# Prologue reordering: value projection split in two around the first head-pair scores, Q/K operand products moved behind the projections, and output-operand cuts moved into the head loop

A Trainium2 kernel in raw Bass, reviewed for correctness before it was run.

## The reference

~~~python
import numpy as np
import jax
import jax.numpy as jnp
def _softmax(x, axis=-1):
    return jax.nn.softmax(x, axis=axis)
def _gelu(x):
    return jax.nn.gelu(x, approximate=True)
def _silu(x):
    return jax.nn.silu(x)
def _sigmoid(x):
    return jax.nn.sigmoid(x)
def _layernorm(x, axis=-1, eps=1e-05):
    m = jnp.mean(x, axis=axis, keepdims=True)
    v = jnp.var(x, axis=axis, keepdims=True)
    return (x - m) / jnp.sqrt(v + eps)
def _scatter_add(tgt, idx, src, axis=0):
    return tgt.at[idx].add(src)
def _segment_sum(src, seg, n):
    return jax.ops.segment_sum(src, seg, n)
kernel_name = 'mk_xattn_seq_d2_seqx_r4_9209bc'
def setup_inputs(seed: int=0):
    np.random.seed(seed)
    _w = jnp.asarray
    def _rec_inputs():
        import jax
        import jax.numpy as jnp
        _rk = jax.random.key(seed)
        x = 7.22e-05 + 1 * jax.random.normal(jax.random.fold_in(_rk, 1), (32, 256, 256), jnp.float32)
        _lenS = 256 - jax.random.randint(jax.random.fold_in(_rk, 7), (32,), 0, max(1, 256 // 4) + 1, jnp.int32)
        _lenS2 = 256 - jax.random.randint(jax.random.fold_in(_rk, 8), (32,), 0, max(1, 256 // 4) + 1, jnp.int32)
        _ctx_1024P = jax.random.normal(jax.random.fold_in(_rk, 11), (32, 16, 256), jnp.float32)
        _ctx_1024c = jax.random.dirichlet(jax.random.fold_in(_rk, 511), 0.3 * jnp.ones((16,), jnp.float32), (32, 256))
        _ctx_1024t = jnp.einsum('bsk,bkd->bsd', _ctx_1024c, _ctx_1024P)
        _ctx_1024t = _ctx_1024t * jax.lax.rsqrt(jnp.mean(jnp.square(_ctx_1024t)) + 1e-12) * 0.953939
        ctx_1024 = 4.13588e-05 + 0.999923 * (_ctx_1024t + 0.3 * jax.random.normal(jax.random.fold_in(_rk, 611), (32, 256, 256), jnp.float32))
        return (x, ctx_1024)
    x, ctx_1024 = _rec_inputs()
    def _L0_xattn_setup():
        import jax, jax.numpy as jnp
        import numpy as np
        NH = 16
        key = jax.random.key(seed)
        ks = jax.random.split(key, 5)
        B, N, D = (4, 512, 256)
        return {'tgt': jax.random.normal(ks[0], (B, N, D), dtype=jnp.float32), 'memory': jax.random.normal(ks[1], (B, N, D), dtype=jnp.float32), 'Wq': jax.random.normal(ks[2], (D, D), dtype=jnp.float32) * (1.0 / np.sqrt(D)), 'Wk': jax.random.normal(ks[3], (D, D), dtype=jnp.float32) * (1.0 / np.sqrt(D)), 'Wv': jax.random.normal(ks[4], (D, D), dtype=jnp.float32) * (1.0 / np.sqrt(D))}
    _L0_xattn_all = _L0_xattn_setup()
    _L0_xattn_in = {k: v for k, v in _L0_xattn_all.items() if k in ('Wq', 'Wk', 'Wv')}
    del _L0_xattn_all
    def _L1_xattn_setup():
        import jax, jax.numpy as jnp
        import numpy as np
        EMBED_DIM = 256
        LN_EPS = 1e-05
        def _layernorm(x, w, b):
            m = jnp.mean(x, axis=-1, keepdims=True)
            v = jnp.mean(jnp.square(x - m), axis=-1, keepdims=True)
            return (x - m) * jax.lax.rsqrt(v + LN_EPS) * w + b
        def _attention(q, k, v, scale):
            scores = jnp.einsum('bqd,bkd->bqk', q, k) * scale
            probs = jax.nn.softmax(scores, axis=-1)
            return jnp.einsum('bqk,bkd->bqd', probs, v)
        key = jax.random.key(seed)
        ks = jax.random.split(key, 16)
        B, SQ, SK, D, H = (8, 577, 13271, EMBED_DIM, 4)
        return {'input_features': jax.random.normal(ks[0], (B, SK, D), jnp.float32), 'query_feature': jax.random.normal(ks[1], (B, SQ, D), jnp.float32), 'norm1_w': jax.random.uniform(ks[2], (D,), jnp.float32, 0.5, 1.5), 'norm1_b': jax.random.normal(ks[3], (D,), jnp.float32) * 0.1, 'norm2_w': jax.random.uniform(ks[4], (D,), jnp.float32, 0.5, 1.5), 'norm2_b': jax.random.normal(ks[5], (D,), jnp.float32) * 0.1, 'norm3_w': jax.random.uniform(ks[6], (D,), jnp.float32, 0.5, 1.5), 'norm3_b': jax.random.normal(ks[7], (D,), jnp.float32) * 0.1, 'gamma1': jax.random.uniform(ks[8], (D,), jnp.float32, 0.5, 1.5), 'gamma2': jax.random.uniform(ks[9], (D,), jnp.float32, 0.5, 1.5), 'fc1_w': jax.random.normal(ks[10], (H, D), jnp.float32) * (1.0 / np.sqrt(D)), 'fc1_b': jax.random.normal(ks[11], (H,), jnp.float32) * 0.01, 'fc2_w': jax.random.normal(ks[12], (D, H), jnp.float32) * (1.0 / np.sqrt(H)), 'fc2_b': jax.random.normal(ks[13], (D,), jnp.float32) * 0.01}
    _L1_xattn_all = _L1_xattn_setup()
    _L1_xattn_in = {k: v for k, v in _L1_xattn_all.items() if k in ('norm1_w', 'norm1_b', 'norm2_w', 'norm2_b', 'norm3_w', 'norm3_b', 'gamma1', 'gamma2', 'fc1_w', 'fc1_b', 'fc2_w', 'fc2_b')}
    del _L1_xattn_all
    return {'x': x, 'ctx_1024': ctx_1024, 'L0_xattn_Wq': _L0_xattn_in['Wq'], 'L0_xattn_Wk': _L0_xattn_in['Wk'], 'L0_xattn_Wv': _L0_xattn_in['Wv'], 'L1_xattn_norm1_w': _L1_xattn_in['norm1_w'], 'L1_xattn_norm1_b': _L1_xattn_in['norm1_b'], 'L1_xattn_norm2_w': _L1_xattn_in['norm2_w'], 'L1_xattn_norm2_b': _L1_xattn_in['norm2_b'], 'L1_xattn_norm3_w': _L1_xattn_in['norm3_w'], 'L1_xattn_norm3_b': _L1_xattn_in['norm3_b'], 'L1_xattn_gamma1': _L1_xattn_in['gamma1'], 'L1_xattn_gamma2': _L1_xattn_in['gamma2'], 'L1_xattn_fc1_w': _L1_xattn_in['fc1_w'], 'L1_xattn_fc1_b': _L1_xattn_in['fc1_b'], 'L1_xattn_fc2_w': _L1_xattn_in['fc2_w'], 'L1_xattn_fc2_b': _L1_xattn_in['fc2_b']}
def reference(x, ctx_1024, L0_xattn_Wq, L0_xattn_Wk, L0_xattn_Wv, L1_xattn_norm1_w, L1_xattn_norm1_b, L1_xattn_norm2_w, L1_xattn_norm2_b, L1_xattn_norm3_w, L1_xattn_norm3_b, L1_xattn_gamma1, L1_xattn_gamma2, L1_xattn_fc1_w, L1_xattn_fc1_b, L1_xattn_fc2_w, L1_xattn_fc2_b):
    import jax
    import jax.numpy as jnp
    def _L0_xattn_ref(tgt, memory, Wq, Wk, Wv):
        import jax, jax.numpy as jnp
        import numpy as np
        NH = 16
        B, N, D = tgt.shape
        dk = D // NH
        scale = 1.0 / np.sqrt(dk)
        q = (tgt @ Wq.T).reshape(B, N, NH, dk).transpose(0, 2, 1, 3)
        k = (memory @ Wk.T).reshape(B, N, NH, dk).transpose(0, 2, 1, 3)
        v = (memory @ Wv.T).reshape(B, N, NH, dk).transpose(0, 2, 1, 3)
        scores = jnp.einsum('bhqd,bhkd->bhqk', q, k) * scale
        probs = jax.nn.softmax(scores, axis=-1)
        att = jnp.einsum('bhqk,bhkd->bhqd', probs, v)
        att = att.transpose(0, 2, 1, 3).reshape(B, N, D)
        tgt2 = att[0]
        return tgt + tgt2
    def _L1_xattn_ref(input_features, query_feature, norm1_w, norm1_b, norm2_w, norm2_b, norm3_w, norm3_b, gamma1, gamma2, fc1_w, fc1_b, fc2_w, fc2_b):
        import jax, jax.numpy as jnp
        import numpy as np
        EMBED_DIM = 256
        LN_EPS = 1e-05
        def _layernorm(x, w, b):
            m = jnp.mean(x, axis=-1, keepdims=True)
            v = jnp.mean(jnp.square(x - m), axis=-1, keepdims=True)
            return (x - m) * jax.lax.rsqrt(v + LN_EPS) * w + b
        def _attention(q, k, v, scale):
            scores = jnp.einsum('bqd,bkd->bqk', q, k) * scale
            probs = jax.nn.softmax(scores, axis=-1)
            return jnp.einsum('bqk,bkd->bqd', probs, v)
        scale = EMBED_DIM ** (-0.5)
        norm_X = _layernorm(input_features, norm1_w, norm1_b)
        norm_F_L = _layernorm(query_feature, norm2_w, norm2_b)
        attended = _attention(norm_F_L, norm_X, norm_X, scale)
        h = jax.nn.gelu(attended @ fc1_w.T + fc1_b, approximate=False)
        cross_attended = h @ fc2_w.T + fc2_b
        norm_cross = _layernorm(cross_attended, norm3_w, norm3_b)
        self_attended = _attention(norm_cross, norm_cross, norm_cross, scale)
        skip_connect = cross_attended + gamma1 * self_attended
        return norm_F_L + gamma2 * skip_connect
    x = _L0_xattn_ref(x, ctx_1024, L0_xattn_Wq, L0_xattn_Wk, L0_xattn_Wv)
    x = _L1_xattn_ref(ctx_1024, x, L1_xattn_norm1_w, L1_xattn_norm1_b, L1_xattn_norm2_w, L1_xattn_norm2_b, L1_xattn_norm3_w, L1_xattn_norm3_b, L1_xattn_gamma1, L1_xattn_gamma2, L1_xattn_fc1_w, L1_xattn_fc1_b, L1_xattn_fc2_w, L1_xattn_fc2_b)
    return x
_drawn_inputs = setup_inputs
def setup_inputs(seed=0):
    import zlib
    import numpy as np
    out = dict(_drawn_inputs(seed))
    spreads = {}
    factors = {'L1_xattn_fc1_b': 4.736}
    for name, (base, spread) in spreads.items():
        noise = np.random.default_rng([zlib.crc32(name.encode()), seed]).standard_normal(out[name].shape)
        drawn = base * np.exp(spread * noise) if base else spread * noise
        out[name] = jnp.asarray(drawn.astype(out[name].dtype))
    for name, factor in factors.items():
        out[name] = (out[name] * factor).astype(out[name].dtype)
    return out
~~~

## The kernel before

This version passed the check below.

Parts that the change does not touch are left out, as marked.

~~~python
from contextlib import ExitStack
import concourse.bass as bass
from concourse import mybir
F32 = mybir.dt.float32
BF16 = mybir.dt.bfloat16
I32 = mybir.dt.int32
ALU = mybir.AluOpType
ACT = mybir.ActivationFunctionType
AX = mybir.AxisListType
P = 128
B = 32
N = 256
D = 256
NT = N // P
DC = D // P
TILES = B * NT
NH = 16
DK = D // NH
H = 4
U = H + 2
EPS = 1e-5
VW = 32
SCALE1 = float(D) ** -0.5
RSQRT_SEED = float(0x5F3759DF)
NEWTON = 3
SLOTS = 8
TBANK = (3, 4, 2)
GROUP = TILES // 2
LATE = {26: (0,), 29: (1,), 30: (2,), 31: (3,), 32: (4,), 33: (5,)}
NEXT = {0: (0,), 2: (1,), 3: (2, 3), 4: (4,), 5: (5,)}
SBANK1 = (0, 1, 5)
SLOTS_L = ((0, 1, 3), (3, 1, 2), (5, 1, 1))
SLOTS_R = ((0, 3, 2), (1, 3, 2), (2, 1, 1))
QUADS = B // 4
SLOT = 64
SU = 6 * U
CO = 2 * H + 2
SC = 6 * CO
HP = [(8 * o + 2 * i + e, 8 * o + 2 * i + e + 2) for o in range(2) for e in range(2) for i in (0, 2)]
NHP = len(HP)
COLS = {}
# ... lines 42 to 46 left out
NPAR = _n
def build(nc, x, ctx, x0t, c0t, wqt, wkt, wvt, params, out):
    stack = ExitStack()
    def sb(name, shape, dt=F32):
        return stack.enter_context(nc.sbuf_tensor(name, shape, dt))
    def sem(name):
        return stack.enter_context(nc.semaphore(name))
    psum = stack.enter_context(nc.psum_tensor("psum", [P, 8 * 512], F32))
# ... lines 55 to 60 left out
    sel = sb("sel", [2 * VW, NT * P], BF16)
    meanw = sb("meanw", [P, P])
    scalew = sb("scalew", [P, P])
    x0T, c0T = sb("x0T", [P, DC, N]), sb("c0T", [P, DC, N])
    wqT, wkT, wvT = (sb(n, [P, DC, D]) for n in ("wqT", "wkT", "wvT"))
# ... lines 66 to 78 left out
    XT = sb("XT", [P, 4, DC, 2 * N])
    Fall = sb("Fall", [P, B, DC, N])
    nmax = sb("nmax", [P, 2, NT])
    E = sb("E", [P, 2, NT * N])
    PT = sb("PT", [P, 8, NT * N])
# ... lines 84 to 86 left out
    OA = sb("OA", [P, QUADS, NT, 4, H + 1])
    a5c = sb("a5c", [P, DC, H + 1])
    MT = sb("MT", [P, DC, U])
    prodQ = sb("prodQ", [P, DC, (H + 1) ** 2])
    prodK = sb("prodK", [P, DC, U * U])
    Q = sb("Q", [P, (H + 1) ** 2])
    K = sb("K", [P, U * U])
# ... lines 94 to 106 left out
    cutR = wkT[:, :, :].rearrange("p c d -> p (c d)")[:, 0:TILES * U].rearrange("p (t k) -> p t k", k=U)
    sU = sb("sU", [P, 2, TILES, SLOT], BF16)
    sC = sb("sC", [P, TILES, SLOT], BF16)
    co = sb("co", [P, TILES, CO])
    Rt = sb("Rt", [P, DC, CO])
    Rcut = sb("Rcut", [P, DC, CO])
    stR = sb("stR", [P, DC, 2, SLOT], BF16)
    RT = sb("RT", [P, DC * P], BF16)
    sT = sb("sT", [P, 2, 2 * NT * P], BF16)
# ... lines 116 to 120 left out
    OB = sb("OB", [P, TILES, U])
# ... lines 122 to 124 left out
    def c_(name, i=None, w=None):
        a, b = COLS[name]
        return par[:, a:b] if i is None else par[:, a + i:a + i + 1]
    par_in, q_in, k_in, v_in = sem("par_in"), sem("q_in"), sem("k_in"), sem("v_in")
    consts = sem("consts")
    q_mm, k_mm, v_mm = sem("q_mm"), sem("k_mm"), sem("v_mm")
    qT_ok, kT_ok, v1_ok = sem("qT_ok"), sem("kT_ok"), sem("v1_ok")
    s0_mm, max0_ok, exp0_ok = sem("s0_mm"), sem("max0_ok"), sem("exp0_ok")
# ... lines 133 to 144 left out
    oq_mm, oTq_ok, ob_mm, o_saved = sem("oq_mm"), sem("oTq_ok"), sem("ob_mm"), sem("o_saved")
    alg = sem("alg")
    mean_mm, qk_mm, gelu_ok = sem("mean_mm"), sem("qk_mm"), sem("gelu_ok")
    r_mm, rt_ok, zero_ok = sem("r_mm"), sem("rt_ok"), sem("zero_ok")
    st_mm, right_ok = sem("st_mm"), sem("right_ok")
    sT_ok = [sem("sT_even"), sem("sT_odd")]
# ... lines 151 to 159 left out
    PAIRS = B // 2
    EARLY = 3
    LEAD = 1
    def halves(v):
        return v.rearrange("p (t d) -> p t d", t=NT)
    def stat(pair, side, m, t, k):
        return bn[:, pair % 4, side, m, 3 * t + k:3 * t + k + 1]
    def root_of(pair, side, m, t):
        return rstd[:, pair % 4, side, NT * m + t:NT * m + t + 1]
    ALG = {}
    def slots(to, w, place):
# ... lines 171 to 176 left out
    SBANK = ((bank[3], bank[4]), (bank[2], bank[7]))
# ... lines 178 to 181 left out
    TURNS = [(p, 0) for p in range(EARLY)] + [(p, 1) for p in range(EARLY)] \
        + [(p, side) for p in range(EARLY, PAIRS) for side in range(2)]
    def turns_to(p, side):
        return 2 * TURNS.index((p, side)) + 2
    def members(g):
        return slice(GROUP * g, GROUP * (g + 1))
# ... lines 188 to 192 left out
    def _(sp):
        sp.dma_start(par[:, :], params).then_inc(par_in, 16)
        for dst, src, arrived in ((x0T, x0t, q_in), (wqT, wqt, q_in), (c0T, c0t, k_in), (wkT, wkt, k_in),
                                  (wvT, wvt, v_in)):
            sp.dma_start(dst[:, :, :], src).then_inc(arrived, 16)
        for p in range(PAIRS):
            if p >= SLOTS // 2:
                sp.wait_ge(t_mm, turns_to(p - SLOTS // 2, 1))
            for src, dst, arrived in ((c_d, cN, c_in), (x_d, xN, x_in)):
                for b in (2 * p, 2 * p + 1):
                    sp.dma_start(dst[:, b % SLOTS, :], src[b, :, :]).then_inc(arrived[b % SLOTS], 16)
        for b in range(B):
            sp.wait_ge(fin_ok, b // 2 + 1)
# ... lines 206 to 208 left out
    def _(dve):
        count = [0]
        def link(ins, name=None):
            ins.then_inc(alg, 1)
            count[0] += 1
            dve.wait_ge(alg, count[0])
            if name:
                ALG[name] = count[0]
        def left_cuts(v, left, to, w):
            link(dve.tensor_copy(slots(to, w, SLOTS_L[0]), repeated(v, 3)))
            link(dve.tensor_tensor(left, v, to[:, :, 0:w], ALU.subtract))
            link(dve.tensor_copy(slots(to, w, SLOTS_L[1]), repeated(left, 2)))
            link(dve.tensor_tensor(to[:, :, 5 * w:6 * w], left, to[:, :, 3 * w:4 * w], ALU.subtract))
        def right_cuts(v, left, to, w):
            link(dve.tensor_copy(slots(to, w, SLOTS_R[0]), repeated(v, 2)))
            link(dve.tensor_copy(to[:, :, 5 * w:6 * w], v))
            link(dve.tensor_tensor(left, v, to[:, :, 0:w], ALU.subtract))
            link(dve.tensor_copy(slots(to, w, SLOTS_R[1]), repeated(left, 2)))
            link(dve.tensor_tensor(to[:, :, 2 * w:3 * w], left, to[:, :, w:2 * w], ALU.subtract))
        dve.wait_ge(par_in, 16)
        a5 = c_("a5").rearrange("p (c k) -> p c k", c=DC)
        link(dve.tensor_scalar(w1s[:, :], c_("w1"), SCALE1, None, ALU.mult))
        link(dve.tensor_scalar(b1s[:, :], c_("b1"), SCALE1, None, ALU.mult))
        link(dve.tensor_scalar(fc1s[:, :, :], c_("fc1").rearrange("p (c k) -> p c k", c=DC), 1.0 / SCALE1, None,
                               ALU.mult), "scaled")
        dve.wait_ge(mean_mm, 1)
        link(dve.tensor_tensor(a5c[:, :, :], a5, bank[6][:, 0:H + 1].unsqueeze(1).to_broadcast([P, DC, H + 1]),
                               ALU.subtract))
        for c in range(DC):
            link(dve.tensor_scalar(MT[:, c, 0:H + 1], a5c[:, c, :], c_("w3", c), None, ALU.mult))
            link(dve.tensor_copy(MT[:, c, U - 1:U], c_("b3", c)))
        for dst, src, n in ((prodQ, a5c, H + 1), (prodK, MT, U)):
            for c in range(DC):
                link(dve.tensor_tensor(dst[:, c, :].rearrange("p (i j) -> p i j", i=n),
                                       src[:, c, :].unsqueeze(2).to_broadcast([P, n, n]),
                                       src[:, c, :].unsqueeze(1).to_broadcast([P, n, n]), ALU.mult), "prods")
        def output_operand(part):
            if part == 0:
                link(dve.tensor_tensor(g12[:, :], c_("g1"), c_("g2"), ALU.mult))
                for c in range(DC):
                    link(dve.tensor_scalar(Rt[:, c, 0:H], a5[:, c, 0:H], c_("g2", c), None, ALU.mult))
                    link(dve.tensor_scalar(Rt[:, c, H:CO], MT[:, c, :], g12[:, c:c + 1], None, ALU.mult))
                    link(dve.scalar_tensor_tensor(Rt[:, c, CO - 1:CO], a5[:, c, H:H + 1], c_("g2", c),
                                                  Rt[:, c, CO - 1:CO], ALU.mult, ALU.add))
                dve.wait_ge(zero_ok, 4)
            else:
                left_cuts(Rt[:, :, :], Rcut[:, :, :], stR[:, :, part - 1, :], CO)
                ALG["stR"] = count[0]
        output_operand(0)
        dve.wait_ge(qk_mm, 1)
        link(dve.tensor_copy(Q[:, :], bank[5][:, 0:(H + 1) ** 2]))
        link(dve.tensor_copy(K[:, :], bank[5][:, 64:64 + U * U]), "QK")
        output_operand(1)
        dve.wait_ge(k_mm, 1)
        for e, m in enumerate(("even", "odd")):
            dve.tensor_scalar(kTm[:, e, :, :], tiles(bank[1]), c_(m), None, ALU.mult).then_inc(kT_ok, 1)
        stats = [0]
        def statistics(b, side):
            src, arrived = ((cN, c_in), (xN, None))[side]
            if side == 0:
                dve.wait_ge(c_in[b % SLOTS], 16 * (b // SLOTS + 1))
            elif b < 2:
                dve.wait_ge(y_first, b + 1)
            else:
                dve.wait_ge(y_ok, b - 1)
            dve.bn_stats(bn[:, (b // 2) % 4, side, b % 2, :],
                         src[:, b % SLOTS, :].rearrange("p (t d) -> p d t", t=NT)).then_inc(st_ok, 1)
            stats[0] += 1
        def variances(p):
            sides = slice(1, 2) if p < EARLY else slice(0, 2)
            dve.wait_ge(st_ok, stats[0])
            if p >= EARLY:
                dve.tensor_scalar(nmean[:, p % 4, :].rearrange("p (m t) -> p m t", t=NT),
                                  bn[:, p % 4, 0, :, :].rearrange("p m (t k) -> p m t k", t=NT)[:, :, :, 1],
                                  -1.0, None, ALU.mult).then_inc(nmean_ok, 1)
            dve.tensor_scalar(vps[:, p % 4, sides, :].rearrange("p s (m t) -> p s m t", t=NT),
                              bn[:, p % 4, sides, :, :].rearrange("p s m (t k) -> p s m t k", t=NT)[:, :, :, :, 2],
                              1.0 / D, EPS, ALU.mult, ALU.add).then_inc(vps_ok, 1)
        def normal(b):
            p, m = b // 2, b % 2
            dve.wait_ge(root_ok, p + 1)
            for t in range(NT):
                own = xN[:, b % SLOTS, t * D:(t + 1) * D]
                dve.tensor_scalar(own, own, stat(p, 1, m, t, 1), root_of(p, 1, m, t), ALU.subtract, ALU.mult)\
                    .then_inc(zy_ok, 1)
        for p in range(NHP + 1):
            if p < NHP:
                dve.wait_ge(s0_mm, p + 1)
                if p >= 2:
                    dve.wait_ge(exp0_ok, 4 * (p - 1))
                for m in range(2):
                    dve.tensor_reduce(hmax[:, 2 * (p % 2) + m, :], tiles(SBANK[p % 2][m]), AX.X, ALU.max, negate=True)\
                        .then_inc(max0_ok, 1)
            if p >= 1:
                dve.wait_ge(p0_mm, 2 * p)
                if p >= 4:
                    dve.wait_ge(o0_mm, (p - 4) // 2 + 1)
                dve.tensor_copy(PT[:, 2 * ((p - 1) % 3) + 1, :], bank[6][:, :]).then_inc(pt0_ok[1], 1)
            if p < NHP:
                if p < 2 * EARLY:
                    statistics(p, 0)
                elif p == 2 * EARLY:
                    dve.wait_ge(st_ok, 2 * EARLY)
                    dve.tensor_scalar(nmean[:, 0:EARLY, :].rearrange("p q (m t) -> p q m t", t=NT),
                                      bn[:, 0:EARLY, 0, :, :].rearrange("p q m (t k) -> p q m t k", t=NT)[:, :, :, :, 1],
                                      -1.0, None, ALU.mult).then_inc(vps_first, 1)
                    dve.tensor_scalar(vps[:, 0:EARLY, 0, :].rearrange("p q (m t) -> p q m t", t=NT),
                                      bn[:, 0:EARLY, 0, :, :].rearrange("p q m (t k) -> p q m t k", t=NT)[:, :, :, :, 2],
                                      1.0 / D, EPS, ALU.mult, ALU.add).then_inc(vps_first, 1)
                if p >= 2 * EARLY:
                    dve.memset(sU[:, p - 2 * EARLY, :, SU:SLOT], 0.0).then_inc(zero_ok, 1)
        output_operand(2)
        dve.wait_ge(o0_mm, NHP // 2)
        dve.tensor_copy(oT[:, 1, :], bank[1][:, :]).then_inc(oT_ok[1], 1)
        dve.wait_ge(ot_mm, 1)
        for t in range(NT):
            o = bank[5 + t][:, :].rearrange("p (h k) -> p h k", h=NH)
            dve.reciprocal(hsum[:, t, :].unsqueeze(2), o[:, :, DK:DK + 1]).then_inc(hsum_ok, 1)
        for t in range(NT):
            o = bank[5 + t][:, :].rearrange("p (o e j k) -> p o e j k", o=2, e=2, j=4)
            to = tgt2[:, t, :].rearrange("p (o j e k) -> p o e j k", o=2, j=4, e=2)
            by = hsum[:, t, :].rearrange("p (o e j) -> p o e j", o=2, e=2)
            dve.wait_ge(hsum_ok, t + 1)
            for half in range(2):
                dve.tensor_tensor(to[:, half], o[:, half, :, :, 0:DK],
                                  by[:, half].unsqueeze(3).to_broadcast([P, 2, 4, DK]), ALU.mult).then_inc(tgt2_ok, 1)
        def spread(ap, w):
            return ap.unsqueeze(2).to_broadcast([P, ap.shape[1], w])
        def products(v, m, n):
            w = big[:, 0:GROUP * n * n].rearrange("p (t j i) -> p t j i", t=GROUP, j=n)
            link(dve.tensor_tensor(w, v.unsqueeze(2).to_broadcast([P, GROUP, n, n]),
                                   m.rearrange("p (j i) -> p j i", j=n).unsqueeze(1).to_broadcast([P, GROUP, n, n]),
                                   ALU.mult))
            return w
        def newton(v, y, t):
            link(dve.tensor_tensor(t, y, y, ALU.mult))
            link(dve.scalar_tensor_tensor(t, t, -0.5, v, ALU.mult, ALU.mult))
            link(dve.scalar_tensor_tensor(y, t, 1.5, y, ALU.add, ALU.mult))
        def algebra(g, part):
            G = members(g)
            oa = OA[:, :, :, :, :].rearrange("p q t i k -> p (q t i) k")[:, G, :]
            w5, v, y, t = W5[:, G, :], var[:, G], r3[:, G], t3[:, G]
            if part == 0:
                dve.wait_ge(o_saved, QUADS // 2 * (g + 1))
                link(dve.reciprocal(rA[:, G].unsqueeze(2), oa[:, :, H:H + 1]))
                link(dve.tensor_tensor(hpre[:, G, :], oa[:, :, 0:H], spread(rA[:, G], H), ALU.mult))
                link(dve.tensor_tensor(hpre[:, G, :], hpre[:, G, :], c_("fc1b").unsqueeze(1).to_broadcast([P, GROUP, H]),
                                       ALU.add), ("hpre", g))
            elif part == 1:
                dve.wait_ge(gelu_ok, g + 1)
                dve.wait_ge(zero_ok, 8)
                link(dve.tensor_reduce(w5, products(ha[:, G, :], Q[:, :], H + 1), AX.X, ALU.add))
                link(dve.tensor_tensor(w5, w5, ha[:, G, :], ALU.mult))
                link(dve.tensor_reduce(v, w5, AX.X, ALU.add))
            elif part == 2:
                link(dve.tensor_scalar(v, v, EPS, None, ALU.add))
                link(dve.tensor_scalar(y.bitcast(I32), v.bitcast(I32), 1, None, ALU.logical_shift_right))
                link(dve.tensor_scalar(y.bitcast(I32), y.bitcast(I32), -1.0, RSQRT_SEED, ALU.mult, ALU.add))
                newton(v, y, t)
            elif part == 3:
                newton(v, y, t)
                newton(v, y, t)
                link(dve.tensor_tensor(u[:, G, 0:H + 1], ha[:, G, :], spread(y, H + 1), ALU.mult), ("u", g))
            elif part == 4:
                link(dve.tensor_reduce(uK[:, G, :], products(u[:, G, :], K[:, :], U), AX.X, ALU.add))
            else:
                left_cuts(uK[:, G, :], cut[:, G, 0:U], sU[:, 0, G, :], U)
                ALG["left", g] = count[0]
        for b in range(2):
            dve.wait_ge(tgt2_ok, 2 * NT)
# ... lines 379 to 482 left out
    def _(pool):
# ... lines 484 to 491 left out
        for m in range(2):
            if m == 1:
                pool.wait_ge(consts, 6)
            pool.affine_select(out=sel[:, :], in_=sel[:, :], compare_op=ALU.not_equal, fill=1.0, base=-VW * m,
                               pattern=[[-1, NT], [0, P]], channel_multiplier=1).then_inc(consts, 1)
        pool.memset(meanw[:, :], 1.0 / D).then_inc(consts, 1)
        pool.memset(scalew[:, :], SCALE1).then_inc(consts, 1)
        pool.memset(v1[:, :, :, DK:DK + 1], 1.0).then_inc(consts, 1)
        pool.memset(V1[:, :, :, :, H:H + 1], 1.0).then_inc(consts, 1)
        pool.memset(v1[:, :, :, DK + 1:VW], 0.0).then_inc(consts, 1)
        pool.memset(minus_half[:, :], -0.5).then_inc(consts, 1)
        pool.memset(ha[:, :, H:H + 1], 1.0).then_inc(zero_ok, 1)
        pool.memset(u[:, :, U - 1:U], 1.0).then_inc(zero_ok, 1)
        pool.memset(co[:, :, CO - 1:CO], 1.0).then_inc(zero_ok, 1)
        pool.memset(stR[:, :, :, :], 0.0).then_inc(zero_ok, 1)
        pool.memset(nm2[:, :, :, :], 0.0).then_inc(zero_ok, 1)
        pool.memset(sC[:, :, SC:SLOT], 0.0).then_inc(zero_ok, 1)
        def add(b):
            pool.wait_ge(x_in[b % SLOTS], 16 * (b // SLOTS + 1))
# ... lines 511 to 514 left out
        def root(p):
            sides = slice(1, 2) if p < EARLY else slice(0, 2)
            n = 2 * NT * (1 if p < EARLY else 2)
            pool.wait_ge(vps_ok, p + 1)
            pool.tensor_tensor(rstd[:, p % 4, sides, :].rearrange("p s k -> p (s k)"),
                               vps[:, p % 4, sides, :].rearrange("p s k -> p (s k)"), minus_half[:, 0:n], ALU.pow)\
                .then_inc(root_ok, 1)
        def normal(b):
            p, m = b // 2, b % 2
            if p < EARLY:
                pool.wait_ge(root_first, 1)
            else:
                pool.wait_ge(nmean_ok, p - EARLY + 1)
                pool.wait_ge(root_ok, p + 1)
            for t in range(NT):
# ... lines 530 to 534 left out
        pool.wait_ge(vps_first, 2)
        pool.tensor_tensor(rstd[:, 0:EARLY, 0, :], vps[:, 0:EARLY, 0, :],
                           minus_half[:, 0:EARLY * 2 * NT].rearrange("p (q k) -> p q k", q=EARLY), ALU.pow)\
            .then_inc(root_first, 1)
        for b in range(2 * EARLY):
            normal(b)
        add(2)
# ... lines 542 to 546 left out
        for b in range(B):
            k, m = b // 2, b % 2
            if k + 3 < PAIRS:
                add(b + 6)
            if m == 0 and k + 2 < PAIRS:
                root(k + 2)
            if EARLY <= k + 2 < PAIRS:
                normal(b + 4)
        def right(g):
            G = members(g)
            to, own, left = sU[:, 1, G, :], u[:, G, :], cutR[:, G, :]
            pool.wait_ge(alg, ALG["u", g])
            pool.wait_ge(zero_ok, 8)
            pool.tensor_copy(slots(to, U, SLOTS_R[0]), repeated(own, 2)).then_inc(right_ok, 1)
            pool.tensor_copy(to[:, :, 5 * U:6 * U], own).then_inc(right_ok, 1)
            pool.tensor_copy(co[:, G, 0:H], ha[:, G, 0:H]).then_inc(right_ok, 1)
            pool.wait_ge(right_ok, 6 * g + 3)
            pool.tensor_tensor(left, own, to[:, :, 0:U], ALU.subtract).then_inc(right_ok, 1)
            pool.wait_ge(right_ok, 6 * g + 4)
            pool.tensor_copy(slots(to, U, SLOTS_R[1]), repeated(left, 2)).then_inc(right_ok, 1)
            pool.wait_ge(right_ok, 6 * g + 5)
            pool.tensor_tensor(to[:, :, 2 * U:3 * U], left, to[:, :, U:2 * U], ALU.subtract).then_inc(right_ok, 1)
        def output_cuts(q):
            own = slice(8 * q, 8 * (q + 1))
            to, v, left = sC[:, own, :], co[:, own, :], cut[:, own, :]
            pool.wait_ge(co_ok, q + 1)
            pool.tensor_copy(slots(to, CO, SLOTS_R[0]), repeated(v, 2)).then_inc(sC_ok, 1)
            pool.tensor_copy(to[:, :, 5 * CO:6 * CO], v).then_inc(sC_ok, 1)
            pool.wait_ge(sC_ok, 5 * q + 2)
            pool.tensor_tensor(left, v, to[:, :, 0:CO], ALU.subtract).then_inc(sC_ok, 1)
            pool.wait_ge(sC_ok, 5 * q + 3)
            pool.tensor_copy(slots(to, CO, SLOTS_R[1]), repeated(left, 2)).then_inc(sC_ok, 1)
            pool.wait_ge(sC_ok, 5 * q + 4)
            pool.tensor_tensor(to[:, :, 2 * CO:3 * CO], left, to[:, :, CO:2 * CO], ALU.subtract).then_inc(sC_ok, 1)
        right(0)
        for p in range(2 * QUADS + 5):
            if p == 4:
                right(1)
            if p % 2 == 1 and 3 <= p < 2 * QUADS + 3:
                output_cuts((p - 3) // 2)
    @block.scalar
    def _(act):
        act.wait_ge(q_mm, 1)
        act.activation(qT[:, :, :], tiles(bank[0]), ACT.Copy, scale=float(DK) ** -0.5).then_inc(qT_ok, 1)
        act.wait_ge(v_mm, 1)
        act.wait_ge(consts, 10)
        for t in range(NT):
            act.activation(v1[:, t, :, 0:DK], bank[2][:, t * D:(t + 1) * D].rearrange("p (h k) -> p h k", h=NH),
                           ACT.Copy).then_inc(v1_ok, 1)
        for p in range(NHP + 1):
            if p == 6:
                act.wait_ge(o0_mm, NHP // 4)
                act.activation(oT[:, 0, :], bank[0][:, :], ACT.Copy).then_inc(oT_ok[0], 1)
            if p < NHP:
                for m in range(2):
                    act.wait_ge(max0_ok, 2 * p + m + 1)
                    if p >= 2:
                        act.wait_ge(p0_mm, 2 * (p - 1))
                    n = 2 * (p % 2) + m
                    for t in range(NT):
                        act.activation(EH(n)[:, t * N:(t + 1) * N], SBANK[p % 2][m][:, t * N:(t + 1) * N], ACT.Exp,
                                       bias=hmax[:, n, t:t + 1]).then_inc(exp0_ok, 1)
            if p >= 1:
                act.wait_ge(p0_mm, 2 * p - 1)
                if p >= 4:
                    act.wait_ge(o0_mm, (p - 4) // 2 + 1)
                act.activation(PT[:, 2 * ((p - 1) % 3), :], bank[5][:, :], ACT.Copy).then_inc(pt0_ok[0], 1)
        def evacuate(p, side):
            for c in range(DC):
                n = turns_to(p, side) - 2 + c
                act.wait_ge(t_mm, n + 1)
                own = bank[TBANK[n % 3]]
                if side == 0:
                    if p >= 4:
                        act.wait_ge(s_mm, 2 * (p - 4) + 2)
                        act.wait_ge(vt_mm, (p - 4) // 2 + 1)
                    act.activation(XT[:, p % 4, c, :], own, ACT.Identity, bias=b1s[:, c:c + 1], scale=w1s[:, c:c + 1])\
                        .then_inc(evac_ok, 1)
                else:
                    act.activation(Fall[:, 2 * p:2 * p + 2, c, :], tiles(own), ACT.Identity, bias=c_("b2", c),
                                   scale=c_("w2", c)).then_inc(evac_ok, 1)
        def hidden(g):
            act.wait_ge(alg, ALG["hpre", g])
            act.activation(ha[:, members(g), 0:H], hpre[:, members(g), :], ACT.Gelu).then_inc(gelu_ok, 1)
        for p in range(EARLY):
            evacuate(p, 0)
        evacuate(0, 1)
        for b in range(B + 1):
            k, m = b // 2, b % 2
            if k + 1 < PAIRS and (m == 1 or k + 1 >= EARLY):
                evacuate(k + 1, m)
            if b >= 1:
# ... lines 639 to 653 left out
                act.activation(RT[:, :], bank[4][:, 0:DC * P // 2].bitcast(BF16), ACT.Copy).then_inc(rt_ok, 1)
        def turned(p):
            act.wait_ge(st_mm, p + 1)
            if p >= 2:
                act.wait_ge(s2_mm, p - 1)
            act.activation(sT[:, 0, :], bank[4][:, 0:NT * P].bitcast(BF16), ACT.Copy).then_inc(sT_ok[0], 1)
        def maxima_turned(p):
            act.wait_ge(m_mm, p + 1)
            if p >= 2:
                act.wait_ge(s2m_mm, p - 1)
            act.activation(nm2T[:, p % 2, :], bank[5][0:2 * VW, 0:P // 2].bitcast(BF16), ACT.Copy).then_inc(m_ok, 1)
        def weights(p):
            act.wait_ge(s2m_mm, p + 1)
            if p >= 4:
                act.wait_ge(o2_mm, p // 2 - 1)
            act.activation(PT2[:, p % 4, :, :].rearrange("p m n -> p (m n)"),
                           scored(p), ACT.Exp).then_inc(exp2_ok, 1)
        def output_turned(q):
            act.wait_ge(ct_mm, q + 1)
            if q >= 2:
                act.wait_ge(f_mm, 2 * q - 2)
            act.activation(cT[:, q % 2, :], bank[4][:, 0:NT * P].bitcast(BF16), ACT.Copy).then_inc(cT_ok, 1)
        turned(0)
        for p in range(2 * QUADS + 3):
            if p < PAIRS:
                maxima_turned(p)
            if p % 2 == 0 and p + 2 < PAIRS:
                turned(p + 2)
            if p < PAIRS:
                weights(p)
            if p == 1:
                hidden(1)
            if p % 2 == 0 and p >= 4:
                output_turned((p - 4) // 2)
    @block.tensor
    def _(pe):
        pe.wait_ge(par_in, 16)
        pe.wait_ge(consts, 9)
        a5 = c_("a5").rearrange("p (c k) -> p c k", c=DC)
        for c in range(DC):
            last = pe.matmul(bank[6][:, 0:H + 1], meanw[:, :], a5[:, c, :], start=c == 0, stop=c == DC - 1)
        last.then_inc(mean_mm, 1)
        def operand_products():
            pe.wait_ge(alg, ALG["prods"])
            for dst, w, src, n in ((0, meanw, prodQ, (H + 1) ** 2), (64, scalew, prodK, U * U)):
                for c in range(DC):
                    last = pe.matmul(bank[5][:, dst:dst + n], w[:, :], src[:, c, :], start=c == 0, stop=c == DC - 1)
            last.then_inc(qk_mm, 1)
        for arrived, n, w, src, b, done in ((q_in, 32, wqT, x0T, 0, q_mm), (k_in, 32, wkT, c0T, 1, k_mm)):
            pe.wait_ge(arrived, n)
            for o in range(2):
                for c in range(DC):
                    last = pe.matmul(bank[b][:, o * N:(o + 1) * N], w[:, c, o * P:(o + 1) * P], src[:, c, :],
                                     start=c == 0, stop=c == DC - 1)
            last.then_inc(done, 1)
            if b == 0:
                operand_products()
        pe.wait_ge(v_in, 16)
        for t in range(NT):
            for c in range(DC):
                last = pe.matmul(bank[2][:, t * D:(t + 1) * D], c0T[:, c, t * P:(t + 1) * P], wvT[:, c, :],
                                 start=c == 0, stop=c == DC - 1)
        last.then_inc(v_mm, 1)
        pe.wait_ge(qT_ok, 1)
        pe.wait_ge(kT_ok, 2)
        def turned(p, side):
            z = (cN, xN)[side]
            for c in range(DC):
                n = turns_to(p, side) - 2 + c
                if n >= 3:
                    pe.wait_ge(evac_ok, n - 2)
                for m in range(2):
                    pe.wait_ge((zc_ok, zy_ok)[side], 2 * (2 * p + m) + 2)
                    for t in range(NT):
                        last = pe.transpose(bank[TBANK[n % 3]][:, m * N + t * P:m * N + (t + 1) * P],
                                            z[:, (2 * p + m) % SLOTS, t * D + c * P:t * D + (c + 1) * P], ident[:, :])
                last.then_inc(t_mm, 1)
        for p in range(NHP + 2):
            if p < NHP:
                if p == 1:
                    pe.wait_ge(v1_ok, 2)
                if p >= 2:
                    pe.wait_ge(exp0_ok, 4 * (p - 1))
                for t in range(NT):
                    for m, h in enumerate(HP[p]):
                        o, q, e = h // 8, 32 * ((h % 8) // 2), h % 2
                        last = pe.matmul(SBANK[p % 2][m][:, t * N:(t + 1) * N], qT[q:q + 32, o, t * P:(t + 1) * P],
                                         kTm[q:q + 32, e, o, :], start=True, stop=True)
                last.then_inc(s0_mm, 1)
            if 1 <= p <= NHP:
                if p == 1:
                    pe.wait_ge(alg, ALG["QK"])
                if p >= 2:
                    pe.wait_ge(pt0_ok[0], p - 1)
                    pe.wait_ge(pt0_ok[1], p - 1)
                for m in range(2):
                    pe.wait_ge(exp0_ok, 4 * (p - 1) + 2 * (m + 1))
                    n = 2 * ((p - 1) % 2) + m
                    for k in range(NT):
                        for t in range(NT):
                            last = pe.transpose(bank[5 + m][:, k * N + t * P:k * N + (t + 1) * P],
                                                EH(n)[:, t * N + k * P:t * N + (k + 1) * P], ident[:, :])
                    last.then_inc(p0_mm, 1)
            if p >= 3 and p % 2 == 1:
                f = (p - 3) // 2
                if f == 0:
                    pe.wait_ge(consts, 12)
                    pe.wait_ge(v1_ok, 2)
                for m in range(2):
                    pe.wait_ge(pt0_ok[m], 2 * f + 2)
                for k in range(NT):
                    for j in range(4):
                        h = 8 * (f // 2) + 2 * j + f % 2
                        last = pe.matmul(bank[f // 2][VW * j:VW * (j + 1), (f % 2) * N:(f % 2 + 1) * N], v1[:, k, h, :],
                                         PT[:, 2 * ((2 * f + j // 2) % 3) + j % 2, k * N:(k + 1) * N],
                                         start=k == 0, stop=k == NT - 1, skip_group_check=True)
                last.then_inc(o0_mm, 1)
        for group in range(NH // 4):
            pe.wait_ge(oT_ok[group // 2], 1)
            for t in range(NT):
                last = pe.transpose(bank[5 + t][:, group * P:(group + 1) * P],
                                    oT[:, group // 2, (group % 2) * N + t * P:(group % 2) * N + (t + 1) * P], ident[:, :])
        last.then_inc(ot_mm, 1)
        for p in range(EARLY):
            turned(p, 0)
        def score(b):
            p, m = b // 2, b % 2
            pe.wait_ge(evac_ok, turns_to(p, 1))
            if b >= 3:
                pe.wait_ge(PT_ok, b - 2)
            for t in range(NT):
                for c in range(DC):
# ... lines 786 to 829 left out
        for b in range(B + 4):
            k, m, q = b // 2, b % 2, b // 4
            if k + 1 < PAIRS and (m == 1 or k + 1 >= EARLY):
                turned(k + 1, m)
            if b < B:
# ... lines 835 to 846 left out
            if b == 30:
                pe.wait_ge(evac_ok, 62)
                pe.wait_ge(alg, ALG["stR"])
                for c in range(DC):
                    last = pe.transpose(bank[4][:, c * P // 2:(c + 1) * P // 2].bitcast(BF16),
                                        stR[:, c, :, :].rearrange("p m r -> p (m r)"), identb[:, :])
                last.then_inc(r_mm, 1)
        def turn(p):
# ... lines 855 to 858 left out
            if p == QUADS:
                pe.wait_ge(alg, ALG["left", 1])
                pe.wait_ge(right_ok, 12)
            for side in range(2):
                for t in range(NT):
                    k = (side * NT + t) * P // 2
                    last = pe.transpose(bank[4][:, k:k + P // 2].bitcast(BF16), couple(sU[:, side, :, :], p // 2, t, p % 2),
                                        identb[:, :])
            last.then_inc(st_mm, 1)
        def scores(p):
# ... lines 869 to 871 left out
            for k in range(NT):
                for m in range(2):
                    rows = slice(SLOT * m, SLOT * m + SU)
                    last = pe.matmul(score_bank(p, m)[:, k * N:(k + 1) * N],
                                     sT[rows, p % 2, k * P:(k + 1) * P], sT[rows, p % 2, NT * P:2 * NT * P],
# ... lines 877 to 922 left out
        def output(n):
# ... lines 924 to 926 left out
            for c in range(DC):
                for m in range(2):
                    rows = slice(SLOT * m, SLOT * m + SC)
                    last = pe.matmul(bank[6 + m][:, c * N:(c + 1) * N], RT[rows, c * P:(c + 1) * P],
                                     cT[rows, (n // 2) % 2, (n % 2) * N:(n % 2 + 1) * N], start=True, stop=True)
            last.then_inc(f_mm, 1)
        pe.wait_ge(alg, ALG["left", 0])
        pe.wait_ge(right_ok, 6)
        pe.wait_ge(zero_ok, 8)
        pe.wait_ge(PT_ok, B)
        pe.wait_ge(rt_ok, 1)
# ... lines 938 to 940 left out
        for p in range(2 * QUADS + 5):
# ... lines 942 to 949 left out
            if p % 2 == 0:
                if 2 <= p < 2 * QUADS + 2:
                    attend((p - 2) // 2)
                if 4 <= p < 2 * QUADS + 4:
                    output_turn((p - 4) // 2)
            elif 3 <= p < 2 * QUADS + 3:
                back((p - 3) // 2)
            if p >= 5:
                output(p - 5)
    stack.close()
def kernel(**inputs):
# ... lines 961 to 989 left out
    args = [nc.dram_tensor(k, v.shape, mybir.dt.from_np(v.dtype), kind="ExternalInput").ap() for k, v in arrays.items()]
    args.append(nc.dram_tensor("out", (B, P, DC, N), F32, kind="ExternalOutput").ap())
# ... lines 992 to 995 left out
~~~

## The change

The change shortens the path to the first attention scores. On the tensor engine the small Q/K products move behind the query and key projections, and the second half of the value projection moves behind the first head pair's scores. The scalar engine evacuates each value half as it arrives, with `v_mm` now counting halves. On the vector engine the masked keys are produced before the Q and K copies, and the last output-operand cuts and both `sU` zero fills fill slack in the late trips of the head loop.

~~~diff
--- before.py
+++ after.py
@@ -254,15 +254,15 @@
             else:
                 left_cuts(Rt[:, :, :], Rcut[:, :, :], stR[:, :, part - 1, :], CO)
                 ALG["stR"] = count[0]
         output_operand(0)
-        dve.wait_ge(qk_mm, 1)
-        link(dve.tensor_copy(Q[:, :], bank[5][:, 0:(H + 1) ** 2]))
-        link(dve.tensor_copy(K[:, :], bank[5][:, 64:64 + U * U]), "QK")
         output_operand(1)
         dve.wait_ge(k_mm, 1)
         for e, m in enumerate(("even", "odd")):
             dve.tensor_scalar(kTm[:, e, :, :], tiles(bank[1]), c_(m), None, ALU.mult).then_inc(kT_ok, 1)
+        dve.wait_ge(qk_mm, 1)
+        link(dve.tensor_copy(Q[:, :], bank[5][:, 0:(H + 1) ** 2]))
+        link(dve.tensor_copy(K[:, :], bank[5][:, 64:64 + U * U]), "QK")
         stats = [0]
         def statistics(b, side):
             src, arrived = ((cN, c_in), (xN, None))[side]
             if side == 0:
@@ -314,11 +314,13 @@
                                       -1.0, None, ALU.mult).then_inc(vps_first, 1)
                     dve.tensor_scalar(vps[:, 0:EARLY, 0, :].rearrange("p q (m t) -> p q m t", t=NT),
                                       bn[:, 0:EARLY, 0, :, :].rearrange("p q m (t k) -> p q m t k", t=NT)[:, :, :, :, 2],
                                       1.0 / D, EPS, ALU.mult, ALU.add).then_inc(vps_first, 1)
-                if p >= 2 * EARLY:
-                    dve.memset(sU[:, p - 2 * EARLY, :, SU:SLOT], 0.0).then_inc(zero_ok, 1)
-        output_operand(2)
+                if p == 2 * EARLY:
+                    for side in range(2):
+                        dve.memset(sU[:, side, :, SU:SLOT], 0.0).then_inc(zero_ok, 1)
+                elif p > 2 * EARLY:
+                    output_operand(2)
         dve.wait_ge(o0_mm, NHP // 2)
         dve.tensor_copy(oT[:, 1, :], bank[1][:, :]).then_inc(oT_ok[1], 1)
         dve.wait_ge(ot_mm, 1)
         for t in range(NT):
@@ -587,11 +589,11 @@
     @block.scalar
     def _(act):
         act.wait_ge(q_mm, 1)
         act.activation(qT[:, :, :], tiles(bank[0]), ACT.Copy, scale=float(DK) ** -0.5).then_inc(qT_ok, 1)
-        act.wait_ge(v_mm, 1)
         act.wait_ge(consts, 10)
         for t in range(NT):
+            act.wait_ge(v_mm, t + 1)
             act.activation(v1[:, t, :, 0:DK], bank[2][:, t * D:(t + 1) * D].rearrange("p (h k) -> p h k", h=NH),
                            ACT.Copy).then_inc(v1_ok, 1)
         for p in range(NHP + 1):
             if p == 6:
@@ -692,29 +694,29 @@
         a5 = c_("a5").rearrange("p (c k) -> p c k", c=DC)
         for c in range(DC):
             last = pe.matmul(bank[6][:, 0:H + 1], meanw[:, :], a5[:, c, :], start=c == 0, stop=c == DC - 1)
         last.then_inc(mean_mm, 1)
-        def operand_products():
-            pe.wait_ge(alg, ALG["prods"])
-            for dst, w, src, n in ((0, meanw, prodQ, (H + 1) ** 2), (64, scalew, prodK, U * U)):
-                for c in range(DC):
-                    last = pe.matmul(bank[5][:, dst:dst + n], w[:, :], src[:, c, :], start=c == 0, stop=c == DC - 1)
-            last.then_inc(qk_mm, 1)
         for arrived, n, w, src, b, done in ((q_in, 32, wqT, x0T, 0, q_mm), (k_in, 32, wkT, c0T, 1, k_mm)):
             pe.wait_ge(arrived, n)
             for o in range(2):
                 for c in range(DC):
                     last = pe.matmul(bank[b][:, o * N:(o + 1) * N], w[:, c, o * P:(o + 1) * P], src[:, c, :],
                                      start=c == 0, stop=c == DC - 1)
             last.then_inc(done, 1)
-            if b == 0:
-                operand_products()
-        pe.wait_ge(v_in, 16)
-        for t in range(NT):
+        def operand_products():
+            pe.wait_ge(alg, ALG["prods"])
+            for dst, w, src, n in ((0, meanw, prodQ, (H + 1) ** 2), (64, scalew, prodK, U * U)):
+                for c in range(DC):
+                    last = pe.matmul(bank[5][:, dst:dst + n], w[:, :], src[:, c, :], start=c == 0, stop=c == DC - 1)
+            last.then_inc(qk_mm, 1)
+        def value_projection(t):
             for c in range(DC):
                 last = pe.matmul(bank[2][:, t * D:(t + 1) * D], c0T[:, c, t * P:(t + 1) * P], wvT[:, c, :],
                                  start=c == 0, stop=c == DC - 1)
-        last.then_inc(v_mm, 1)
+            last.then_inc(v_mm, 1)
+        operand_products()
+        pe.wait_ge(v_in, 16)
+        value_projection(0)
         pe.wait_ge(qT_ok, 1)
         pe.wait_ge(kT_ok, 2)
         def turned(p, side):
             z = (cN, xN)[side]
@@ -739,8 +741,10 @@
                         o, q, e = h // 8, 32 * ((h % 8) // 2), h % 2
                         last = pe.matmul(SBANK[p % 2][m][:, t * N:(t + 1) * N], qT[q:q + 32, o, t * P:(t + 1) * P],
                                          kTm[q:q + 32, e, o, :], start=True, stop=True)
                 last.then_inc(s0_mm, 1)
+            if p == 0:
+                value_projection(1)
             if 1 <= p <= NHP:
                 if p == 1:
                     pe.wait_ge(alg, ALG["QK"])
                 if p >= 2:
~~~

## The check

The check is the build for the chip, then a run in the instruction-level simulator with its race detector on. The run must end, and the outputs must be finite and agree with the reference within bounds. The ways it can end:

A. it passes
B. a data race: two accesses to the same memory (SBUF, PSUM or DRAM) that nothing orders, a PSUM bank conflict among them
C. a semaphore race: a wait that different increments can meet, or an increment or clear that is not ordered with a wait and can change what the wait sees
D. deadlock or hang: instructions wait on each other for ever, whether the build finds the cycle, the simulator stops, or the run times out
E. NaN or inf turns up in an output or on the way
F. wrong values: finite, but they differ from the reference by more than the check allows
G. a read of memory that was never written or still holds another tile's data, or an access out of bounds
H. the build refuses the kernel: no space, an operand or instruction that the hardware rules do not allow, or a check of the builder such as low-precision accumulation
I. the chip stops the program with an error

## The review, before the run

**Bank 2, the split value projection (least trusted).**
- Before the change, PE wrote both 256-column halves and incremented `v_mm` once. ACT read bank 2 only after that.
- Now `value_projection(0)` writes `bank[2][:, 0:256]` and raises `v_mm` to 1. That releases ACT's `act.wait_ge(v_mm, t + 1)` at t=0, and ACT reads columns 0:256 into `v1[:, 0]`.
- PE then waits only for `pe.wait_ge(qT_ok, 1)` and `pe.wait_ge(kT_ok, 2)`, issues the p=0 scores into banks 3 and 4, and runs `value_projection(1)`. That writes `bank[2][:, 256:512]` on all 128 partitions.
- `qT_ok` comes from the ACT instruction before the `v1` read, so it says nothing about that read. `kT_ok` comes from DVE, which has waited on `k_mm`, `zero_ok`, `alg` and `mean_mm`, none of them downstream of `v1_ok`.
- The first PE wait on `v1_ok` is at p == 1, after the second half has been issued. No chain of semaphores therefore orders ACT's first read against PE's second write.
- The columns are disjoint, but the bank and all four quadrants are the same. A PSUM bank is 2 KiB, or 512 fp32, so both halves share one bank. The Trainium skill's "PSUM — Partial Sum Buffer" page says two engines on one bank and quadrant collide even at disjoint columns, and asks for guarding by bank.
- In time, four fp32 score matmuls of 256 columns sit between the two accesses, so they probably do not overlap. ACT also waits for `consts` 10 from Pool. An ordering-based detector at bank granularity reports this pair. One that compares only bytes would not.
- The rest of the visible head phase keeps readers and PE writes in separate banks or behind a wait. Scores alternate banks 3/4 and 2/7 behind `exp0_ok`, and transposes use banks 5 and 6 behind both `pt0_ok` semaphores. No visible line shows this unordered pattern already being tolerated.

**Written bits in bank 2.** The second half's `start` clears the bank's bits, but the first group is already closed and its data stays. The old code did the same. Safe.

**Bank 2 reuse by scores.** p=1 writes bank 2 after `pe.wait_ge(v1_ok, 2)`, which covers both ACT reads. Safe.

**Counts on `v_mm`.** There are two PE increments in order, and the ACT waits are 1 and 2. No progress cycle: PE reaches `value_projection(1)` without needing `v1_ok`, and ACT then proceeds to the exponentials. Safe.

**Q/K products, bank 5.**
- PE issues mean, q, k, then waits on `ALG["prods"]`. DVE reaches that count needing only `par_in` and `mean_mm`.
- DVE then runs the Rt work, `kTm` after `k_mm`, and the Q and K copies after `qk_mm`. There is no cycle.
- PE's first transpose into bank 5 or 6 waits for `ALG["QK"]`, whose recorded count moves with the code. Safe.

**Output operand.**
- Part 1 needs Rt and the `stR` fill, covered by `dve.wait_ge(zero_ok, 4)` in part 0.
- Part 2 runs once, at p=7 (NHP=8, 2*EARLY=6). `Rcut` reuse is serialised by `link`.
- `ALG["stR"]` keeps its last value, and PE is traced after DVE. Safe.

**`zero_ok`.** Pool gives 6 and DVE now gives 2 at p=6, so the total is still 8 for the waits on 8. DVE waits on 4 before adding its own. Both `sU` sides are still filled. Safe.

**Late read of `c0T` and `wvT`.** They are now read after the first scores. The one visible alias of a projection operand, `cutR` over `wkT`, is written only after `ALG["u", g]`. Other aliases may sit in omitted lines, but late-phase writers would follow PE's later work. Small risk.

**Shapes and numerics.** Operands, dtypes and accumulation order are unchanged.

The missing piece is a PE wait on `v1_ok` ≥ 1 before the second half, or a separate bank for it.

Chances: A 0.25, B 0.67, C 0.02, D 0.02, E 0.01, F 0.01, G 0.01, H 0.005, I 0.005.

Forecast: B.

## The result

The version failed with a data race.

~~~text
PsumBankConflict: PSUM bank conflict (core 0): Activation READ(psum) and the earlier PE WRITE(psum) both use PSUM bank 2, partitions 0-31, and nothing orders them: the earlier instruction is PE instruction #22 and engine Activation is only synchronized with PE instructions through #16. Two engines may not access one 2048-byte PSUM bank within the same 32-partition quadrant at the same time, reads included and whether or not their bytes overlap (here partitions 0-127 on PE and 0-127 on Activation): the bank is one single-ported RAM per partition and the hardware does not arbitrate. On trn2 the NEFF runs to completion and NRT reports TRAINIUM_NC_ERROR_TYPE_PSUM_COLLISION (NRT_EXEC_COMPLETED_WITH_ERR, code 1004), a colliding read can return corrupted data and a colliding Activation or DVE write is mostly dropped; measured for every pairing of a PE write, an Activation read or write and a DVE read or write in one block, clean across quadrants and across banks. Order the two with a semaphore wait, or put them on different banks. (neuron-cc's scheduler fences such pairs, in a pass concourse does not run; Tile serializes the accesses to each PSUM bank.)
Prior Instruction I-2064 :  PE Matmult out=[dt.float32@psum_set+1280:[[4096, 128], [1, 256]]] in=[dt.float32@wvT_set+256:[[512, 128], [1, 256]], dt.float32@c0T_set+384:[[512, 128], [1, 128]]] start_tensor_calc=False stop_tensor_calc=True tile_size=(128, 128) tile_position=(0, 0)  update:S[v_mm]++1
Current Instruction I-1416 : ACT Activation wait:S[v_mm]>=1 out=[dt.float32@kv_set+1024:[[2048, 128], [32, 16], [1, 16]]] in=[dt.float32@psum_set+1024:[[4096, 128], [1, 256]], 0, 1, 0] func=ActivationFunctionType.Copy  update:S[v1_ok]++1
~~~

## The repair

A later version passed the same check. Against the failing version:

~~~diff
--- before.py
+++ after.py
@@ -587,19 +587,19 @@
             if p % 2 == 1 and 3 <= p < 2 * QUADS + 3:
                 output_cuts((p - 3) // 2)
     @block.scalar
     def _(act):
         act.wait_ge(q_mm, 1)
         act.activation(qT[:, :, :], tiles(bank[0]), ACT.Copy, scale=float(DK) ** -0.5).then_inc(qT_ok, 1)
         act.wait_ge(consts, 10)
         for t in range(NT):
             act.wait_ge(v_mm, t + 1)
-            act.activation(v1[:, t, :, 0:DK], bank[2][:, t * D:(t + 1) * D].rearrange("p (h k) -> p h k", h=NH),
+            act.activation(v1[:, t, :, 0:DK], bank[(2, 7)[t]][:, 0:D].rearrange("p (h k) -> p h k", h=NH),
                            ACT.Copy).then_inc(v1_ok, 1)
         for p in range(NHP + 1):
             if p == 6:
                 act.wait_ge(o0_mm, NHP // 4)
                 act.activation(oT[:, 0, :], bank[0][:, :], ACT.Copy).then_inc(oT_ok[0], 1)
             if p < NHP:
                 for m in range(2):
                     act.wait_ge(max0_ok, 2 * p + m + 1)
                     if p >= 2:
@@ -704,19 +704,19 @@
             last.then_inc(done, 1)
         def operand_products():
             pe.wait_ge(alg, ALG["prods"])
             for dst, w, src, n in ((0, meanw, prodQ, (H + 1) ** 2), (64, scalew, prodK, U * U)):
                 for c in range(DC):
                     last = pe.matmul(bank[5][:, dst:dst + n], w[:, :], src[:, c, :], start=c == 0, stop=c == DC - 1)
             last.then_inc(qk_mm, 1)
         def value_projection(t):
             for c in range(DC):
-                last = pe.matmul(bank[2][:, t * D:(t + 1) * D], c0T[:, c, t * P:(t + 1) * P], wvT[:, c, :],
+                last = pe.matmul(bank[(2, 7)[t]][:, 0:D], c0T[:, c, t * P:(t + 1) * P], wvT[:, c, :],
                                  start=c == 0, stop=c == DC - 1)
             last.then_inc(v_mm, 1)
         operand_products()
         pe.wait_ge(v_in, 16)
         value_projection(0)
         pe.wait_ge(qT_ok, 1)
         pe.wait_ge(kT_ok, 2)
         def turned(p, side):
             z = (cN, xN)[side]
~~~

## Which parts matter

Each of these was run through the same check:

- only the part of the repair at lines 596 to 596 (from `act.activation(v1[:, t, :, 0:DK], bank[2][:, t * D:(t + 1) * D].rearra`) of the failing version: failed with a data race, as before
- only the part of the repair at lines 713 to 713 (from `last = pe.matmul(bank[2][:, t * D:(t + 1) * D], c0T[:, c, t * P:(t + 1`) of the failing version: read memory that it had not written, or went out of bounds ("RuntimeError: Attempt to read data for psum tensor psum (id: 1) accessed memory that's uninitialized")

## Why

**The fault.** PSUM bank 2 holds both halves of the value projection: `bank[2][:, t * D:(t + 1) * D]` with D = 256. The two halves fill the 512 fp32 columns of that 2 KiB bank.

The old version wrote both halves and raised `v_mm` once, so ACT's first read came after every PE write of the two halves. The failing version raises `v_mm` after each half. It also moves the second half behind the first scores with `if p == 0:` and `value_projection(1)`. ACT's `act.wait_ge(v_mm, t + 1)` at t = 0 therefore orders its read of columns 0:256 only after the first half.

**The numbers in the message.** Count PE's matmuls from 1:

- mean: 2, giving #1 and #2
- query: 4, to #6
- key: 4, to #10
- Q/K products: 2 × 2 = 4, to #14
- `value_projection(0)`: 2, to #16
- scores at p = 0: 2 tiles × 2 heads = 4, to #20
- `value_projection(1)`: 2, to #22

"Only synchronized with PE instructions through #16" is thus exactly what `v_mm` ≥ 1 guarantees, and #22 is the last matmul of the second half.

The operands agree. PE's output `psum_set+1280` is 2·512 + 256, the t = 1 half. Its input `c0T_set+384` is 256 + 128, so c = 1 and t = 1. ACT's input `psum_set+1024` is the t = 0 half.

**Nothing orders the other direction either.** Between #16 and #21, PE waits only on `qT_ok` and `kT_ok`. `qT_ok` comes from the ACT instruction before the read. `kT_ok` comes from DVE, whose visible waits do not depend on `v1_ok`. PE's first `pe.wait_ge(v1_ok, 2)` is at p == 1, after both matmuls have been issued.

The columns are disjoint, but bank and quadrants are shared, and the detector works on those.

**The repair.** The PE line sends the halves to `bank[(2, 7)[t]][:, 0:D]`, so the second half no longer touches the bank that ACT may be reading. The ACT line reads each half from the same place.

The single-part runs show that neither line is enough. The ACT line alone leaves PE's second half in bank 2, and the race stays. The PE line alone moves the data to bank 7 while ACT still reads `bank[2]` columns 256:512 for t = 1. The run ends with "accessed memory that's uninitialized". So the PE line removes the conflict, and the ACT line must follow it for the data to be found.

This is a cure and does not merely quiet the checker. ACT reads bank 2 after `v_mm` ≥ 1 and bank 7 after `v_mm` ≥ 2. The next PE writes to those banks are the p = 1 scores, since `SBANK` has `(bank[2], bank[7])` for odd p. Those scores are issued after `pe.wait_ge(v1_ok, 2)`, which covers both ACT reads. The two engines can still overlap as the change wanted.

**What did not need mending.** The moved Q/K products, the later Q and K copies, the `sU` fills, `output_operand(2)` in the head loop and the `consts` wait placed before `v_mm` all stay unchanged in the passing version.

**What is not settled.** The message calls the PE write the earlier instruction, so the simulator met the write before the read. Why ACT was that late is not shown. Whether the two accesses overlapped in time is not shown either. A PE wait on `v1_ok` ≥ 1 before the second half would also order the pair (not run).

## On a chip

It can do harm if the two accesses coincide: the Trainium skill's "PSUM — Partial Sum Buffer" page measures a TensorE write against a ScalarE read of one bank and quadrant, even at disjoint columns, as a `PSUM_COLLISION` (status 1004), and says that colliding readers mostly get wrong data. The tool message says the same. Whether the timing on a chip would bring them together is not shown, and if the two stay well apart in time the first half's data are untouched, since the columns differ.

## The review in hindsight

The forecast was right, and the step that decided it was the search for an edge in the reverse direction. The review noted that `qT_ok` "comes from the ACT instruction before the `v1` read, so it says nothing about that read", that `kT_ok` does not depend on `v1_ok`, and that the first PE wait on `v1_ok` comes after the second half. It then compared by bank and quadrant instead of by column. It named a separate bank as one remedy, which is what the repair uses.

One flaw is real but small. The review pictured ACT's read first and PE's write second, and said "four fp32 score matmuls of 256 columns sit between the two accesses, so they probably do not overlap". The message has the opposite order: the PE write is the earlier instruction. That spacing bounds nothing, because ACT's read may come at any time after `v_mm` reaches 1 and `consts` reaches 10. The review had found that no chain of semaphores orders ACT's first read against PE's second write, and that should have removed the estimate. The conclusion did not depend on it.

## What to carry to other kernels

When one semaphore increment for a whole PSUM bank is split into one increment per half, the reader of the first half can run free of the writer of the second. Check for an edge in both directions, and compare by bank and 32-partition quadrant, because disjoint columns do not separate engines. If the halves are meant to overlap across engines, give each its own bank, check that bank's other users, and change writer and reader together: here, moving only the writer led to a read of unwritten PSUM.
